# A change to a kernel

A Trainium2 kernel in Tile for eight cores. Each change is traced through the code before it is run; then its result is given, and at the end why.

## The inputs

From the reference program:

~~~python
kernel_name = 'mk_conv_preact_d2_conv_nchw512_ab1c07'
_drawn_inputs = setup_float32
def setup_float32(seed: int = 0):
    np.random.seed(seed)
    _w = jnp.asarray
    def _rec_inputs():
        import jax
        import jax.numpy as jnp
        _gk = jax.random.key(0)
        x = -0.0002928 + 1 * jax.random.normal(jax.random.fold_in(_gk, 1), (8, 512, 32, 32), jnp.float32)
        return x
    x = _rec_inputs()
    def _L0_conv_setup():
        import jax, jax.numpy as jnp
        import numpy as np
        DIM = 512
        NUM_HEADS = 8
        KEY_DIM = 64
        VALUE_DIM = 64
        key = jax.random.key(0)
        k1, k2, k3, k4, k5 = jax.random.split(key, 5)
        s = DIM ** (-0.5)
        x = jax.random.normal(k1, (8, DIM, 32, 32), dtype=jnp.float32)
        query_proj = jax.random.normal(k2, (NUM_HEADS, KEY_DIM, DIM), dtype=jnp.float32) * s
        key_proj = jax.random.normal(k3, (DIM, KEY_DIM), dtype=jnp.float32) * s
        value_proj = jax.random.normal(k4, (DIM, VALUE_DIM), dtype=jnp.float32) * s
        out_proj = jax.random.normal(k5, (DIM, NUM_HEADS, VALUE_DIM), dtype=jnp.float32) * s
        return {'x': x, 'query_proj': query_proj, 'key_proj': key_proj, 'value_proj': value_proj, 'out_proj': out_proj}
    _L0_conv_all = _L0_conv_setup()
    _L0_conv_in = {k: v for k, v in _L0_conv_all.items() if k in ('query_proj', 'key_proj', 'value_proj', 'out_proj', )}
    del _L0_conv_all
    def _L1_conv_setup():
        import jax, jax.numpy as jnp
        import numpy as np
        key = jax.random.key(0)
        k1, k2, k3, k4, k5 = jax.random.split(key, 5)
        B, Cin, H, W = (64, 512, 28, 28)
        Cout, Rout, Rin, KH, KW = (512, 128, 128, 3, 3)
        scale = 0.05
        return {'x': jax.random.normal(k1, (B, Cin, H, W), dtype=jnp.float32), 'first_factor': jax.random.normal(k2, (Rin, Cin), dtype=jnp.float32) * scale, 'core_tensor': jax.random.normal(k3, (Rout, Rin, KH, KW), dtype=jnp.float32) * scale, 'last_factor': jax.random.normal(k4, (Cout, Rout), dtype=jnp.float32) * scale, 'bias': jax.random.normal(k5, (Cout,), dtype=jnp.float32) * scale}
    _L1_conv_all = _L1_conv_setup()
    _L1_conv_in = {k: v for k, v in _L1_conv_all.items() if k in ('first_factor', 'core_tensor', 'last_factor', 'bias', )}
    del _L1_conv_all
    return {
        "x": x,
        "L0_conv_query_proj": _L0_conv_in["query_proj"],
        "L0_conv_key_proj": _L0_conv_in["key_proj"],
        "L0_conv_value_proj": _L0_conv_in["value_proj"],
        "L0_conv_out_proj": _L0_conv_in["out_proj"],
        "L1_conv_first_factor": _L1_conv_in["first_factor"],
        "L1_conv_core_tensor": _L1_conv_in["core_tensor"],
        "L1_conv_last_factor": _L1_conv_in["last_factor"],
        "L1_conv_bias": _L1_conv_in["bias"],
    }
def setup_float32(seed=0):
    import zlib
    import numpy as np
    out = dict(_drawn_inputs(seed))
    spreads = {}
    factors = {}
    for name, (base, spread) in spreads.items():
        noise = np.random.default_rng([zlib.crc32(name.encode()), seed]).standard_normal(out[name].shape)
        drawn = base * np.exp(spread * noise) if base else spread * noise
        out[name] = jnp.asarray(drawn.astype(out[name].dtype))
    for name, factor in factors.items():
        out[name] = (out[name] * factor).astype(out[name].dtype)
    return out
def setup_inputs():
    return {k: jnp.asarray(v).astype(jnp.bfloat16) for k, v in setup_float32(0).items()}
~~~

## The kernel

This version passes the check below.

~~~python
import numpy as np
from contextlib import ExitStack
import ml_dtypes
import concourse.bass as bass
import concourse.tile as tile
from concourse import mybir
from concourse.libnrt import (
    PhysicalAddress,
    get_dma_mask_from_physical,
    logical_to_physical_core_id,
)
F32 = mybir.dt.float32
BF16 = mybir.dt.bfloat16
ACT = mybir.ActivationFunctionType
ALU = mybir.AluOpType
def input_shard_spec():
    return {"x": (("core_a", "core_b", "hbm"), None, None, None)}
def kernel(tc: tile.TileContext, ins: dict, outs: list) -> None:
    nc = tc.nc
    out = outs[0]
    x = ins["x"][0].rearrange("(t p) h w -> p t (h w)", p=128)
    wq = ins["L0_conv_query_proj"].rearrange("h k d -> (h k) d").rearrange("(c p) d -> p c d", p=128)
    wk = ins["L0_conv_key_proj"].rearrange("(t p) k -> p t k", p=128)
    wv = ins["L0_conv_value_proj"].rearrange("(t p) k -> p t k", p=128)
    wo = ins["L0_conv_out_proj"].rearrange("d h v -> d (h v)").rearrange("(t p) e -> p t e", p=128)
    ff = ins["L1_conv_first_factor"]
    core = ins["L1_conv_core_tensor"].rearrange("p q a b -> p q (a b)")
    lf = ins["L1_conv_last_factor"].rearrange("(t p) r -> p t r", p=128)
    bias = ins["L1_conv_bias"].rearrange("(t p) -> p t", p=128)
    ident_np = np.eye(128, dtype=np.float32).astype(ml_dtypes.bfloat16)
    group_np = np.kron(np.eye(8), np.full((16, 16), 1.0 / 16)).astype(np.float32)
    ident_d = nc.inline_tensor(ident_np, name="ident_c")
    group_d = nc.inline_tensor(group_np, name="group_c")
    with (
        tc.tile_pool(name="const", bufs=1) as cp,
        tc.tile_pool(name="pp", bufs=3) as pp,
        tc.tile_pool(name="small", bufs=4) as sp,
        tc.tile_pool(name="psM", bufs=2, space=bass.MemoryType.PSUM) as psM,
        ExitStack() as tail_pools,
    ):
        loop_pools = ExitStack()
        psS = loop_pools.enter_context(tc.tile_pool(name="psS", bufs=2, space=bass.MemoryType.PSUM))
        psO = loop_pools.enter_context(tc.tile_pool(name="psO", bufs=1, space=bass.MemoryType.PSUM))
        fixed = tc.manual_schedule(
            engines={mybir.EngineType.PE, mybir.EngineType.Activation, mybir.EngineType.DVE}
        )
        fixed.__enter__()
        res = cp.tile([128, 8, 2, 2, 2, 512], BF16, name="res")
        collective = tc.collective(replica_groups=[list(range(8))], shared_outs=[res[:]], sems=8)
        cc_ = collective.__enter__()
        x_sb = cp.tile([128, 4, 1024], BF16, name="x_sb")
        for t in (0, 2):
            nc.sync.dma_start(out=x_sb[:, t, :], in_=x[:, t, :])
            nc.scalar.dma_start(out=x_sb[:, t + 1, :], in_=x[:, t + 1, :])
        nc.scalar.preload_act_table_set("natural_log_exp_and_others")
        group = cp.tile([128, 128], F32, name="group")
        nc.sync.dma_start(out=group[:], in_=group_d[:, :])
        ident = cp.tile([128, 128], BF16, name="ident")
        nc.sync.dma_start(out=ident[:], in_=ident_d[:, :])
        wq_n = cp.tile([128, 4, 512], BF16, name="wq_n")
        for cols in (slice(0, 256), slice(256, 512)):
            nc.sync.dma_start(out=wq_n[:, :, cols], in_=wq[:, :, cols])
        wkk = cp.tile([128, 4, 128], BF16, name="wkk")
        nc.sync.dma_start(out=wkk[:, :, 0:64], in_=wk)
        wv_n = cp.tile([128, 4, 64], BF16, name="wv_n")
        nc.sync.dma_start(out=wv_n[:], in_=wv)
        wo_n = cp.tile([128, 4, 512], BF16, name="wo_n")
        nc.sync.dma_start(out=wo_n[:], in_=wo)
        ff_n = cp.tile([128, 512], BF16, name="ff_n")
        nc.sync.dma_start(out=ff_n[:], in_=ff[:, :])
        lf_n = cp.tile([128, 4, 128], BF16, name="lf_n")
        nc.sync.dma_start(out=lf_n[:], in_=lf)
        core_n = cp.tile([128, 128, 9], BF16, name="core_n")
        nc.sync.dma_start(out=core_n[:], in_=core)
        bias_b = cp.tile([128, 4], BF16, name="bias_b")
        with nc.allow_non_contiguous_dma(reason="512 bias words"):
            nc.sync.dma_start(out=bias_b[:], in_=bias)
        warm = cp.tile([128, 512], BF16, name="warm")
        nc.vector.memset(warm[:], 0.0)
        pw = psM.tile([128, 512], F32, name="pw", tag="m")
        def keep_warm(k):
            for _ in range(k):
                nc.tensor.matmul(pw[:], lhsT=warm[:, 0:128], rhs=warm[:], start=True, stop=True)
        eps = cp.tile([128, 1], F32, name="eps")
        nc.vector.memset(eps[:], 1e-5)
        v_sb = cp.tile([128, 8, 65], BF16, name="v_sb")
        nc.gpsimd.memset(v_sb[:, :, 64:65], 1.0)
        half_group = cp.tile([128, 128], F32, name="half_group")
        nc.gpsimd.tensor_scalar(out=half_group[:], in0=group[:], scalar1=0.5, scalar2=None, op0=ALU.mult)
        rpad = cp.tile([128, 34, 34], BF16, name="rpad")
        nc.gpsimd.memset(rpad[:], 0.0)
        nc.gpsimd.tensor_copy(out=wkk[:, :, 64:128], in_=wkk[:, :, 0:64])
        bias_sb = cp.tile([128, 4], F32, name="bias_sb")
        nc.gpsimd.tensor_copy(out=bias_sb[:], in_=bias_b[:])
        def stats_dve(st, pieces, name):
            bn = sp.tile([128, len(pieces), 6], F32, name="bn_" + name)
            for j, piece in enumerate(pieces):
                nc.vector.bn_stats(out=bn[:, j, :], in_=piece)
            nc.vector.bn_aggr(out=st, in_=bn[:])
            nc.vector.scalar_tensor_tensor(
                out=st[:, 1:2], in0=st[:, 0:1], scalar=st[:, 0:1], in1=st[:, 1:2], op0=ALU.mult, op1=ALU.add
            )
        def stats_act(st, src, copy, name):
            junk = pp.tile([128, 1024], BF16, name="junk", bufs=2)
            n = src.shape[-1]
            nc.scalar.activation(
                out=junk[:, 0:n], in_=src, func=ACT.Square, scale=1.0 / 32.0, accum_out=st[:, 1:2]
            )
            if copy is None:
                junk = pp.tile([128, 1024], BF16, name="junk", bufs=2)
                nc.scalar.activation(
                    out=junk[:, 0:n], in_=src, func=ACT.Copy, scale=1.0 / 1024.0, accum_out=st[:, 0:1]
                )
            else:
                nc.scalar.activation(out=copy, in_=src, func=ACT.Copy, accum_out=st[:, 0:1])
        def variance(ps, k, name):
            var = sp.tile([128, k], F32, name="var_" + name)
            for i in range(k):
                nc.vector.tensor_scalar(
                    out=var[:, i:i + 1], in0=ps[:, i, 0:1], scalar1=ps[:, i, 0:1], scalar2=ps[:, i, 1:2],
                    op0=ALU.mult, op1=ALU.subtract,
                )
            mean = sp.tile([128, k], F32, name="mean_" + name)
            nc.vector.tensor_copy(out=mean[:], in_=ps[:, :, 0])
            return mean, var
        def inverse_deviation(var, k, name):
            scale = sp.tile([128, k], F32, name="scale_" + name)
            nc.scalar.activation(out=scale[:], in_=var[:], func=ACT.Ln, scale=-1.0, bias=eps[:])
            nc.scalar.activation(out=scale[:], in_=scale[:], func=ACT.Exp, scale=-0.5)
            return scale
        def normalise(out, src, mean, scale):
            nc.vector.tensor_scalar(out=out, in0=src, scalar1=mean, scalar2=scale, op0=ALU.subtract, op1=ALU.mult)
        stats1 = cp.tile([128, 4, 2], F32, name="stats1")
        stats1b = cp.tile([128, 2], F32, name="stats1b")
        stats_act(stats1[:, 1, :], x_sb[:, 1, :], None, "a")
        stats_act(stats1b, x_sb[:, 3, 512:1024], None, "a")
        stats_dve(stats1[:, 0, :], [x_sb[:, 0, 0:512], x_sb[:, 0, 512:1024]], "a")
        stats_dve(stats1[:, 2, :], [x_sb[:, 2, 0:512], x_sb[:, 2, 512:1024]], "a")
        stats_dve(stats1[:, 3, :], [x_sb[:, 3, 0:512]], "a3")
        wqT = cp.tile([128, 4, 512], BF16, name="wqT")
        woT = cp.tile([128, 4, 512], BF16, name="woT")
        ffT = cp.tile([128, 4, 128], BF16, name="ffT")
        lfT = cp.tile([128, 4, 128], BF16, name="lfT")
        coreT = cp.tile([128, 9, 128], BF16, name="coreT")
        keep_warm(17)
        pq16 = psS.tile([128, 4, 512], BF16, name="ps")
        def transpose_wq(t):
            for c in range(4):
                nc.tensor.transpose(pq16[:, t, c * 128:(c + 1) * 128], wq_n[:, c, t * 128:(t + 1) * 128], ident[:])
        for t in range(2):
            transpose_wq(t)
        ps1 = psM.tile([128, 4, 2], F32, name="ps1", tag="m")
        nc.tensor.matmul(ps1[:, 0:3, :], lhsT=group[:], rhs=stats1[:, 0:3, :], start=True, stop=True)
        nc.tensor.matmul(ps1[:, 3, :], lhsT=group[:], rhs=stats1b[:], start=True, stop=False)
        nc.tensor.matmul(ps1[:, 3, :], lhsT=half_group[:], rhs=stats1[:, 3, :], start=False, stop=True)
        for t in range(2):
            nc.scalar.copy(out=wqT[:, t, :], in_=pq16[:, t, :])
        mean1, var1 = variance(ps1, 4, "a")
        scale1 = inverse_deviation(var1, 4, "a")
        for t in range(2, 4):
            transpose_wq(t)
        nc.scalar.copy(out=wqT[:, 2:4, :], in_=pq16[:, 2:4, :])
        keep_warm(3)
        xn = cp.tile([128, 4, 1024], BF16, name="xn")
        for t in range(4):
            normalise(xn[:, t, 0:512], x_sb[:, t, 0:512], mean1[:, t:t + 1], scale1[:, t:t + 1])
        ones = cp.tile([128, 1], F32, name="ones")
        nc.gpsimd.memset(ones[:], 1.0)
        good = cp.tile([128, 2, 4], F32, name="good")
        nc.gpsimd.memset(good[:], 0.0)
        kk = cp.tile([128, 1024], BF16, name="kk")
        q_sb = cp.tile([128, 4, 1024], BF16, name="q_sb")
        shift = cp.tile([128, 1], F32, name="shift")
        mean_x = sp.tile([128, 4], F32, name="mean_x")
        nc.gpsimd.tensor_copy(out=mean_x[:, 0:3], in_=stats1[:, 0:3, 0])
        nc.gpsimd.tensor_scalar(
            out=mean_x[:, 3:4], in0=stats1[:, 3, 0:1], scalar1=0.5, scalar2=stats1b[:, 0:1], op0=ALU.mult, op1=ALU.add
        )
        nc.gpsimd.tensor_tensor(out=mean_x[:], in0=mean_x[:], in1=mean1[:], op=ALU.subtract)
        mean_xn = sp.tile([128, 4], BF16, name="mean_xn")
        nc.gpsimd.tensor_tensor(out=mean_xn[:], in0=mean_x[:], in1=scale1[:], op=ALU.mult)
        early = psS.tile([128, 2, 512], F32, name="ps")
        def project_key_mean():
            for t in range(4):
                nc.tensor.matmul(
                    early[:, 0, 0:1], lhsT=wkk[:, t, :], rhs=mean_xn[:, t:t + 1], start=t == 0, stop=t == 3
                )
            nc.scalar.activation(out=shift[:], in_=early[:, 0, 0:1], func=ACT.Copy, scale=-1.0)
        def project_k(j):
            pk = psM.tile([128, 512], F32, name="pk", tag="m")
            for t in range(4):
                nc.tensor.matmul(pk[:], lhsT=wkk[:, t, :], rhs=xn[:, t, j * 512:(j + 1) * 512], start=t == 0, stop=t == 3)
                if t < 3:
                    yield
            if j == 0:
                nc.scalar.activation(out=kk[:, 0:256], in_=pk[:, 0:256], func=ACT.Identity, bias=shift[:])
            first = 256 if j == 0 else 0
            nc.vector.tensor_scalar(
                out=kk[:, j * 512 + first:(j + 1) * 512], in0=pk[:, first:512], scalar1=shift[:], scalar2=None,
                op0=ALU.add,
            )
        def project_q_pair(g, u):
            pq = psM.tile([128, 2, 256], F32, name="pq", tag="m")
            cols = slice(u * 256, (u + 1) * 256)
            for i in range(2):
                for t in range(4):
                    c = 2 * g + i
                    nc.tensor.matmul(
                        pq[:, i, :], lhsT=wqT[:, t, c * 128:(c + 1) * 128], rhs=xn[:, t, cols],
                        start=t == 0, stop=t == 3,
                    )
                    if t % 2 == 1 and (i, t) != (1, 3):
                        yield
            nc.vector.tensor_copy(out=q_sb[:, 2 * g:2 * g + 2, cols], in_=pq[:])
        def project_first_q():
            for c in range(2):
                pq = psM.tile([128, 256], F32, name="pq0", tag="m") if c == 0 else early[:, 1, 0:256]
                for t in range(4):
                    nc.tensor.matmul(
                        pq[:], lhsT=wqT[:, t, c * 128:(c + 1) * 128], rhs=xn[:, t, 0:256], start=t == 0, stop=t == 3
                    )
                if c == 0:
                    nc.scalar.copy(out=q_sb[:, c, 0:256], in_=pq[:])
                else:
                    nc.vector.tensor_copy(out=q_sb[:, c, 0:256], in_=pq[:])
        def project_q(c, j):
            pq = psM.tile([128, 512], F32, name="pqj", tag="m")
            for t in range(4):
                nc.tensor.matmul(
                    pq[:], lhsT=wqT[:, t, c * 128:(c + 1) * 128], rhs=xn[:, t, j * 512:(j + 1) * 512],
                    start=t == 0, stop=t == 3,
                )
                if t < 3:
                    yield
            nc.vector.tensor_copy(out=q_sb[:, c, j * 512:(j + 1) * 512], in_=pq[:])
        def project_v(half):
            pv = psM.tile([128, 4, 64], F32, name="pv", tag="m")
            for i in range(4):
                m = half * 4 + i
                for t in range(4):
                    nc.tensor.matmul(
                        pv[:, i, :], lhsT=xn[:, t, m * 128:(m + 1) * 128], rhs=wv_n[:, t, :],
                        start=t == 0, stop=t == 3,
                    )
                if i == 1:
                    yield
            nc.vector.tensor_copy(out=v_sb[:, half * 4:half * 4 + 4, 0:64], in_=pv[:])
        def run(gen):
            for _ in gen:
                pass
        def factor_weights(turned, part):
            pt = psM.tile([128, 4, 128], BF16, name="ptw", tag="m")
            for t in range(4):
                nc.tensor.transpose(pt[:, t, :], part(t), ident[:])
            nc.vector.tensor_copy(out=turned[:], in_=pt[:])
            return
            yield
        def conv_weights(part):
            first = part * 3
            pt = psM.tile([128, 3, 128], BF16, name="ptc", tag="m")
            for i in range(3):
                nc.tensor.transpose(pt[:, i, :], core_n[:, :, first + i], ident[:])
            nc.vector.tensor_copy(out=coreT[:, first:first + 3, :], in_=pt[:])
            return
            yield
        x1 = cp.tile([128, 4, 1024], BF16, name="x1")
        xn2 = cp.tile([128, 4, 1024], BF16, name="xn2")
        stats2 = cp.tile([128, 4, 2], F32, name="stats2")
        steps = [(u, g, m) for u in range(4) for g in range(2) for m in range(8)]
        scores = {}
        now = 0
        def emit_scores(s):
            u, g, m = s
            ps = psS.tile([128, 2, 512], F32, name="ps")
            for cc in range(2):
                for e in range(2):
                    nc.tensor.matmul(
                        ps[:, e, cc * 256:(cc + 1) * 256],
                        lhsT=kk[e * 64:(e + 1) * 64, m * 128:(m + 1) * 128],
                        rhs=q_sb[e * 64:(e + 1) * 64, 2 * g + cc, u * 256:(u + 1) * 256], start=True, stop=True,
                    )
            scores[s] = ps
        def transpose_o(o_sb, oT, g):
            pt = psM.tile([128, 512], BF16, name="pto", tag="m")
            for cc in range(2):
                for i in range(2):
                    nc.tensor.transpose(
                        pt[:, (cc * 2 + i) * 128:(cc * 2 + i + 1) * 128],
                        o_sb[:, cc * 2 + i, :, :].rearrange("p e v -> p (e v)"), ident[:]
                    )
            nc.vector.tensor_copy(out=oT[:, 2 * g:2 * g + 2, :].rearrange("p c n -> p (c n)"), in_=pt[:])
            return
            yield
        def project_out(oT, u, par):
            px = psM.tile([128, 512], F32, name="px", tag="m")
            for c in range(4):
                nc.tensor.matmul(px[:], lhsT=oT[:, c, par::2], rhs=woT[:, c, :], start=c == 0, stop=c == 3)
                if c < 3:
                    yield
            cols = slice(par * 512, (par + 1) * 512)
            nc.vector.tensor_tensor(out=x1[:, u, cols], in0=px[:], in1=x_sb[:, u, cols], op=ALU.add)
            if par == 1:
                stats_dve(stats2[:, u, :], [x1[:, u, 0:512], x1[:, u, 512:1024]], "b")
                if u < 2:
                    add_extra(norm2(u), now + 2, now + 6)
        def norm2(u):
            ps = psM.tile([128, 1, 2], F32, name="ps2", tag="m")
            nc.tensor.matmul(ps[:, 0, :], lhsT=group[:], rhs=stats2[:, u, :], start=True, stop=True)
            mean2, var2 = variance(ps, 1, "b")
            def rest():
                scale2 = inverse_deviation(var2, 1, "b")
                normalise(xn2[:, u, :], x1[:, u, :], mean2[:, 0:1], scale2[:, 0:1])
            side.setdefault(now + 2, []).append(rest)
            return
            yield
        queue = []
        side = {}
        ended = [-1, -1]
        def add_extra(gen, ready, soft, hard=10000):
            queue.append([False, ready, soft, hard, gen])
        def run_extras(n, budget):
            while queue:
                due = any(item[3] <= n for item in queue)
                if budget <= 0 and not due:
                    return
                items = [item for item in queue if item[0]]
                if not items:
                    items = [item for item in queue if item[1] <= n]
                    if not due and ended[-2] >= n:
                        return
                if not items:
                    return
                item = min(items, key=lambda it: (it[3] > n, it[2]))
                item[0] = True
                budget -= 1
                if next(item[4], "end") == "end":
                    queue.remove(item)
                    ended.append(n)
        project_key_mean()
        run(project_k(0))
        project_first_q()
        for t in range(4):
            normalise(xn[:, t, 512:1024], x_sb[:, t, 512:1024], mean1[:, t:t + 1], scale1[:, t:t + 1])
        def evacuate_wo(c):
            nc.vector.tensor_copy(out=woT[:, c, :], in_=po16[:, c, :])
        po16 = psO.tile([128, 4, 512], BF16, name="po")
        for c in range(4):
            for t in range(4):
                nc.tensor.transpose(po16[:, c, t * 128:(t + 1) * 128], wo_n[:, t, c * 128:(c + 1) * 128], ident[:])
        for c in range(4):
            side.setdefault(1 + c, []).append(lambda c=c: evacuate_wo(c))
        emit_scores(steps[0])
        emit_scores(steps[1])
        run(project_k(1))
        add_extra(project_q_pair(1, 0), 0, 3, 4)
        add_extra(project_v(0), 0, 5, 5)
        add_extra(project_v(1), 0, 6, 6)
        add_extra(project_q_pair(0, 1), 0, 10, 12)
        add_extra(project_q_pair(1, 1), 0, 16, 20)
        for c in range(4):
            add_extra(project_q(c, 1), 0, (23, 25, 27, 29)[c], 28 if c < 2 else 36)
        for part in range(3):
            add_extra(conv_weights(part), 0, (44, 48, 52)[part])
        add_extra(factor_weights(ffT, lambda t: ff_n[:, t * 128:(t + 1) * 128]), 0, 40)
        add_extra(factor_weights(lfT, lambda t: lf_n[:, t, :]), 0, 42)
        outputs = {}
        def divide(po, o_sb, first, count):
            po4 = po[:, :, 0:260].rearrange("p e (i v) -> p e i v", v=65)
            nc.vector.tensor_tensor(
                out=o_sb[:, first:first + count].rearrange("p i e v -> p e i v"),
                in0=po4[:, :, first:first + count, 0:64],
                in1=rec_of[id(po)][:, :, first:first + count].unsqueeze(3).to_broadcast([128, 2, count, 64]),
                op=ALU.mult,
            )
        rec_of = {}
        quad_out = []
        def reciprocals(po):
            po4 = po[:, :, 0:260].rearrange("p e (i v) -> p e i v", v=65)
            rec = sp.tile([128, 2, 4], F32, name="rec")
            nc.vector.reciprocal(out=rec[:], in_=po4[:, :, :, 64])
            rec_of[id(po)] = rec
            nc.vector.scalar_tensor_tensor(
                out=good[:], in0=po4[:, :, :, 64], scalar=1e30, in1=good[:], op0=ALU.is_le, op1=ALU.add
            )
        def finish_quad(u, g, n):
            po = outputs.pop((u, g))
            reciprocals(po)
            o_sb = pp.tile([128, 4, 2, 64], BF16, name="o_sb", bufs=2)
            divide(po, o_sb, 0, 4)
            if g == 0:
                outputs[u] = pp.tile([128, 4, 256], BF16, name="oT", bufs=2)
            oT = outputs[u]
            if u == 3:
                quad_out.append(o_sb)
                return
            add_extra(transpose_o(o_sb, oT, g), n + 2, n + 8)
            if g == 1:
                add_extra(project_out(oT, u, 0), n + 3, n + (24 if u < 2 else 6))
                add_extra(project_out(oT, u, 1), n + 3, n + (25 if u < 2 else 7))
        def accumulate(step, half, p, first, last):
            u, g, m = step
            if first:
                outputs[u, g] = psO.tile([128, 2, 512], F32, name="po")
            po = outputs[u, g]
            for i in range(4):
                for r in range(2):
                    e = half ^ r
                    rows = slice(r * 64, (r + 1) * 64)
                    nc.tensor.matmul(
                        po[:, e, i * 65:(i + 1) * 65], lhsT=p[rows, e, i * 128:(i + 1) * 128], rhs=v_sb[rows, m, :],
                        start=first and i == 0, stop=last and i == 3, skip_group_check=True,
                    )
        def accumulate_whole(step, p):
            u, g, m = step
            if m == 0:
                outputs[u, g] = psO.tile([128, 2, 512], F32, name="po")
            po = outputs[u, g]
            for e in range(2):
                for i in range(4):
                    nc.tensor.matmul(
                        po[:, e, i * 65:(i + 1) * 65], lhsT=p[:, e, i * 128:(i + 1) * 128], rhs=v_sb[:, m, :],
                        start=m == 0 and i == 0, stop=m == 7 and i == 3, skip_group_check=True,
                    )
        halved = 7
        plan = {}
        for quad in range(8):
            base = 8 * quad
            own = steps[base:base + 8]
            if quad < halved:
                first = quad % 2
                order = [(base + 7, first, range(0, 4)), (base + 8, first, range(4, 8)),
                         (base + 11, 1 - first, range(0, 4)), (base + 12, 1 - first, range(4, 8))]
                for phase, half, ms in order:
                    plan.setdefault(phase, []).extend((own[m], half) for m in ms)
            else:
                for m in range(8):
                    plan.setdefault(base + max(m, 5), []).append((own[m], None))
        probs = {}
        for n in range(len(steps)):
            now = n
            s = steps[n]
            p = pp.tile([128, 2, 512], BF16, name="p", bufs=14)
            nc.scalar.activation(out=p[:], in_=scores.pop(s)[:], func=ACT.Exp)
            probs[s] = p
            for fn in side.pop(n, ()):
                fn()
            if n + 2 < len(steps):
                emit_scores(steps[n + 2])
            for step, half in plan.get(n, ()):
                u, g, m = step
                if half is None:
                    accumulate_whole(step, probs.pop(step))
                    finished = m == 7
                else:
                    second = half != (2 * u + g) % 2
                    accumulate(step, half, probs[step], m == 0 and not second, m == 7 and second)
                    if second:
                        probs.pop(step)
                    finished = m == 7 and second
                if finished and n < len(steps) - 1:
                    finish_quad(u, g, n)
            if n == 61:
                run_extras(1000, 1000)
                assert not queue
            elif n < 7 or n % 8 in (1, 2, 5, 6):
                run_extras(n, 2)
            elif n in (59, 60):
                run_extras(n, 1)
            if n == 62:
                oT = outputs[3]
                pt = psS.tile([128, 2, 1024], BF16, name="ps")
                for i in range(4):
                    nc.tensor.transpose(
                        pt[:, 0, i * 128:(i + 1) * 128], quad_out[0][:, i].rearrange("p e v -> p (e v)"), ident[:]
                    )
                nc.vector.tensor_copy(out=oT[:, 0:2, :].rearrange("p c n -> p (c n)"), in_=pt[:, 0, 0:512])
            if n == 62:
                px3 = [psM.tile([128, 512], F32, name="px3", tag="m") for _ in range(2)]
                for par in range(2):
                    nc.tensor.matmul(
                        px3[par][:], lhsT=ident[:], rhs=x_sb[:, 3, par * 512:(par + 1) * 512], start=True, stop=False
                    )
        assert not queue and not probs and not side
        po = outputs.pop((3, 1))
        oT = outputs.pop(3)
        reciprocals(po)
        o_sb = pp.tile([128, 4, 2, 64], BF16, name="o_sb", bufs=2)
        divide(po, o_sb, 0, 2)
        divide(po, o_sb, 2, 2)
        loop_pools.close()
        psT = tail_pools.enter_context(tc.tile_pool(name="psT", bufs=4, space=bass.MemoryType.PSUM))
        def bank(dtype=F32):
            return psT.tile([128, 2048 // mybir.dt.size(dtype)], dtype, name="bank")
        def r_part(pr, j, t):
            nc.tensor.matmul(
                pr[j][:], lhsT=ffT[:, t, :], rhs=xn2[:, t, j * 512:(j + 1) * 512], start=t == 0, stop=t >= 2,
                skip_group_check=t == 3,
            )
        def out_part(par, c):
            nc.tensor.matmul(px3[par][:], lhsT=oT[:, c, par::2], rhs=woT[:, c, :], start=False, stop=c == 3)
        def group_mean(pairs, name):
            ps = bank()
            for i, (weights, st) in enumerate(pairs):
                nc.tensor.matmul(ps[:, 0:2], lhsT=weights[:], rhs=st, start=i == 0, stop=i == len(pairs) - 1)
            return variance(ps[:, 0:2].unsqueeze(1), 1, name)
        for c in range(2):
            out_part(0, c)
        turned = []
        for cc in range(2):
            turned.append(bank(BF16))
            for i in range(2):
                nc.tensor.transpose(
                    turned[cc][:, i * 128:(i + 1) * 128],
                    o_sb[:, cc * 2 + i, :, :].rearrange("p e v -> p (e v)"), ident[:]
                )
        for c in range(2):
            out_part(1, c)
        nc.scalar.copy(out=oT[:, 2, :], in_=turned[0][:, 0:256])
        nc.vector.tensor_copy(out=oT[:, 3, :], in_=turned[1][:, 0:256])
        mean_2, var_2 = group_mean([(group, stats2[:, 2, :])], "u")
        scale_2 = inverse_deviation(var_2, 1, "u")
        ps_good = bank()
        nc.tensor.matmul(ps_good[0:1, 0:8], lhsT=ones[:], rhs=good[:].rearrange("p e i -> p (e i)"), start=True, stop=True)
        rows_good = sp.tile([1, 1], F32, name="rows_good")
        nc.vector.tensor_reduce(out=rows_good[:], in_=ps_good[0:1, 0:8], axis=mybir.AxisListType.X, op=ALU.add)
        unsafe = cp.tile([1, 1], mybir.dt.int32, name="unsafe")
        nc.vector.tensor_scalar(out=unsafe[:], in0=rows_good[:], scalar1=8192.0, scalar2=None, op0=ALU.is_lt)
        for par in range(2):
            for c in (2, 3):
                out_part(par, c)
        tail_a = sp.tile([128, 2], F32, name="tail_a")
        tail_b = sp.tile([128, 2], F32, name="tail_b")
        stats_act(tail_a, px3[0][:], None, "t")
        normalise(xn2[:, 2, :], x1[:, 2, :], mean_2[:, 0:1], scale_2[:, 0:1])
        stats_dve(tail_b, [px3[1][:]], "t")
        nc.scalar.copy(out=x1[:, 3, 0:512], in_=px3[0][:])
        pr = [psT.tile([128, 512], F32, name="pr", bufs=2) for _ in range(2)]
        for j in range(2):
            for t in range(2):
                r_part(pr, j, t)
        mean2, var2 = group_mean([(group, tail_a[:]), (half_group, tail_b[:])], "t")
        for j in range(2):
            r_part(pr, j, 2)
        dummy = bank()
        for _ in range(3):
            nc.tensor.matmul(dummy[:], lhsT=warm[:, 0:128], rhs=warm[:], start=True, stop=True)
        nc.vector.tensor_copy(out=x1[:, 3, 512:1024], in_=px3[1][:])
        scale2 = inverse_deviation(var2, 1, "t")
        for j in range(2):
            cols = slice(j * 512, (j + 1) * 512)
            normalise(xn2[:, 3, cols], x1[:, 3, cols], mean2[:, 0:1], scale2[:, 0:1])
        y_sb = cp.tile([128, 1024], BF16, name="y_sb")
        mine = [[cp.tile([128, 2, 512], BF16, name=f"mine{j}{h}") for h in range(2)] for j in range(2)]
        def residual(j):
            pz = []
            for d in range(4):
                pz.append(bank())
                nc.tensor.matmul(
                    pz[d][:], lhsT=ident[:], rhs=x1[:, d, j * 512:(j + 1) * 512], start=True, stop=False
                )
            return pz
        def convolve(j):
            py = psM.tile([128, 512], F32, name="py", tag="m")
            for a in range(9):
                dy, dx = a // 3, a % 3
                nc.tensor.matmul(
                    py[:], lhsT=coreT[:, a, :], rhs=rpad[:, 16 * j + dy:16 * j + dy + 16, dx:dx + 32],
                    start=a == 0, stop=a == 8,
                )
            nc.scalar.copy(out=y_sb[:, j * 512:(j + 1) * 512], in_=py[:])
        def last_factor(j, pz):
            cols = slice(j * 512, (j + 1) * 512)
            for d in range(4):
                nc.tensor.matmul(pz[d][:], lhsT=lfT[:, d, :], rhs=y_sb[:, cols], start=False, stop=True)
                dst = mine[j][d // 2][:, d % 2, :]
                if d % 2 == 0:
                    nc.vector.tensor_scalar(
                        out=dst, in0=pz[d][:], scalar1=bias_sb[:, d:d + 1], scalar2=None, op0=ALU.add
                    )
                else:
                    nc.scalar.activation(out=dst, in_=pz[d][:], func=ACT.Identity, bias=bias_sb[:, d:d + 1])
        def factored_convolution(pr):
            for j in range(2):
                r_part(pr, j, 3)
            nc.vector.tensor_copy(out=rpad[:, 1:17, 1:33], in_=pr[0][:].rearrange("p (a b) -> p a b", b=32))
            nc.scalar.copy(out=rpad[:, 17:33, 1:33], in_=pr[1][:].rearrange("p (a b) -> p a b", b=32))
            pz = residual(0)
            convolve(0)
            last_factor(0, pz)
            convolve(1)
            pz = residual(1)
            last_factor(1, pz)
        redo = nc.values_load(unsafe[0:1, 0:1], min_val=0, max_val=1)
        fixed.__exit__(None, None, None)
        with tc.If(redo != 0, preferred_fallthrough_block=False):
            with tc.For_i(0, 4096, 128) as at:
                q_rows = pp.tile([128, 128], BF16, name="q_rows", bufs=1)
                nc.vector.tensor_copy(out=q_rows[:], in_=q_sb[:].rearrange("p c n -> p (c n)")[:, bass.ds(at, 128)])
                o_rows = pp.tile([128, 2, 64], BF16, name="o_rows", bufs=1)
                for e in range(2):
                    rows = slice(e * 64, e * 64 + 64)
                    halves = [bank(), bank()]
                    top = sp.tile([128, 3], F32, name="top")
                    for j in range(2):
                        nc.tensor.matmul(
                            halves[j][:], lhsT=q_rows[rows, :], rhs=kk[rows, j * 512:(j + 1) * 512],
                            start=True, stop=True,
                        )
                        nc.vector.tensor_reduce(
                            out=top[:, j:j + 1], in_=halves[j][:], axis=mybir.AxisListType.X, op=ALU.max
                        )
                    nc.vector.tensor_scalar(
                        out=top[:, 2:3], in0=top[:, 0:1], scalar1=top[:, 1:2], scalar2=-1.0, op0=ALU.max, op1=ALU.mult
                    )
                    p_row = pp.tile([128, 1024], BF16, name="p_row", bufs=1)
                    for j in range(2):
                        nc.scalar.activation(
                            out=p_row[:, j * 512:(j + 1) * 512], in_=halves[j][:], func=ACT.Exp, bias=top[:, 2:3]
                        )
                    turned_p = bank(BF16)
                    for m in range(8):
                        nc.tensor.transpose(
                            turned_p[:, m * 128:(m + 1) * 128], p_row[:, m * 128:(m + 1) * 128], ident[:]
                        )
                    p_col = pp.tile([128, 1024], BF16, name="p_col", bufs=1)
                    nc.vector.tensor_copy(out=p_col[:], in_=turned_p[:])
                    po_row = bank()
                    for m in range(8):
                        nc.tensor.matmul(
                            po_row[:, 0:65], lhsT=p_col[:, m * 128:(m + 1) * 128], rhs=v_sb[:, m, :],
                            start=m == 0, stop=m == 7,
                        )
                    rec_row = sp.tile([128, 1], F32, name="rec_row")
                    nc.vector.reciprocal(out=rec_row[:], in_=po_row[:, 64:65])
                    nc.vector.tensor_scalar(
                        out=o_rows[:, e, :], in0=po_row[:, 0:64], scalar1=rec_row[:, 0:1], scalar2=None, op0=ALU.mult
                    )
                turned_o = bank(BF16)
                nc.tensor.transpose(turned_o[:, 0:128], o_rows[:].rearrange("p e v -> p (e v)"), ident[:])
                nc.vector.tensor_copy(
                    out=xn[:].rearrange("p c n -> p (c n)")[:, bass.ds(at, 128)], in_=turned_o[:, 0:128]
                )
            for u in range(4):
                for par in range(2):
                    px = bank()
                    for c in range(4):
                        nc.tensor.matmul(
                            px[:], lhsT=xn[:, c, u * 256 + par:(u + 1) * 256:2], rhs=woT[:, c, :],
                            start=c == 0, stop=c == 3,
                        )
                    cols = slice(par * 512, (par + 1) * 512)
                    nc.vector.tensor_tensor(out=x1[:, u, cols], in0=px[:], in1=x_sb[:, u, cols], op=ALU.add)
                stats_dve(stats2[:, u, :], [x1[:, u, 0:512], x1[:, u, 512:1024]], "b")
                mean_f, var_f = group_mean([(group, stats2[:, u, :])], "f")
                scale_f = inverse_deviation(var_f, 1, "f")
                normalise(xn2[:, u, :], x1[:, u, :], mean_f[:, 0:1], scale_f[:, 0:1])
            for t in range(3):
                r_part(pr, 0, t)
                r_part(pr, 1, t)
        fixed = tc.manual_schedule(
            engines={mybir.EngineType.PE, mybir.EngineType.Activation, mybir.EngineType.DVE}
        )
        fixed.__enter__()
        factored_convolution(pr)
        fixed.__exit__(None, None, None)
        groups = {"own": (1,), "across": (4, 5), "beside": (2, 3), "corner": (6, 7)}
        sems = {}
        for g, ranks in groups.items():
            for j in range(2):
                sems[g, j] = cc_.sems[len(sems)]
        group_of = {r: g for g, ranks in groups.items() for r in ranks}
        for j, h in ((0, 0), (0, 1), (1, 0), (1, 1)):
            for arm in tc.SwitchCoreId([mybir.EngineType.Pool, mybir.EngineType.SP], n=256):
                rank = arm.logical % 8
                base = arm.logical - rank
                phys0 = logical_to_physical_core_id(base, arm.node_id_4)
                if rank:
                    pa = PhysicalAddress.from_phys(phys0)
                    cc_.remote_dma(
                        res[:, rank, j, h], mine[j][h][:], remote_sem=sems[group_of[rank], j], pid=pa.pnc,
                        routing_id=pa.rid, dma_engine_mask=get_dma_mask_from_physical(arm.pa.phys, phys0),
                    )
                    continue
                def store(engine, r, j, first, count, src):
                    engine.dma_start(
                        out=out[r, first * 128:(first + count) * 128, 16 * j:16 * j + 16].rearrange(
                            "(d p) h w -> p d (h w)", p=128
                        ),
                        in_=src,
                    )
                def receive(engine, g, j):
                    ranks = groups[g]
                    count = sum(
                        get_dma_mask_from_physical(
                            logical_to_physical_core_id(base + r, arm.node_id_4), phys0
                        ).bit_count()
                        for r in ranks
                    )
                    cc_.wait_inc(sems[g, j], 2 * count, acquire=[res[:, ranks[0]:ranks[-1] + 1, j]])
                    for r in ranks:
                        store(engine, r, j, 0, 4, res[:, r, j].rearrange("p h d n -> p (h d) n"))
                if (j, h) == (0, 0):
                    cc_.wait_entry_barrier(synchronizes=[res[:]])
                store(nc.sync, 0, j, 2 * h, 2, mine[j][h][:])
                if (j, h) == (0, 1):
                    receive(nc.sync, "own", 0)
                if (j, h) == (1, 1):
                    receive(nc.sync, "across", 0)
                    receive(nc.gpsimd, "beside", 0)
                    receive(nc.sync, "own", 1)
                    receive(nc.gpsimd, "corner", 0)
                    receive(nc.sync, "across", 1)
                    receive(nc.gpsimd, "beside", 1)
                    receive(nc.gpsimd, "corner", 1)
        collective.__exit__(None, None, None)
~~~

## The check

Each version is built for the chip and then run in the instruction-level simulator with its race detector on. The run must end, and the outputs must be finite and agree with the reference within bounds. A version can fail by a data race, a semaphore race, a deadlock, NaN or inf, wrong values, a read of memory that it has not written, or a refusal by the build. The simulator fills memory that was never written with NaN and refuses most reads of bytes that still belong to an earlier tile. Tile gives a tile its slot at its first write; tiles of one tag take their slots in the order in which the code first writes them, while other ready work may be reordered; a deadlock over slots is found when the kernel is built.

## Change 1, to the kernel above

~~~diff
--- before.py
+++ after.py
@@ -114,14 +114,18 @@
             else:
                 nc.scalar.activation(out=copy, in_=src, func=ACT.Copy, accum_out=st[:, 0:1])
         def variance(ps, k, name):
+            mean = sp.tile([128, k], F32, name="mean_" + name)
             var = sp.tile([128, k], F32, name="var_" + name)
-            for i in range(k):
+            if k == 1:
                 nc.vector.tensor_scalar(
-                    out=var[:, i:i + 1], in0=ps[:, i, 0:1], scalar1=ps[:, i, 0:1], scalar2=ps[:, i, 1:2],
+                    out=var[:], in0=ps[:, 0, 0:1], scalar1=ps[:, 0, 0:1], scalar2=ps[:, 0, 1:2],
                     op0=ALU.mult, op1=ALU.subtract,
                 )
-            mean = sp.tile([128, k], F32, name="mean_" + name)
-            nc.vector.tensor_copy(out=mean[:], in_=ps[:, :, 0])
+                nc.vector.tensor_copy(out=mean[:], in_=ps[:, :, 0])
+            else:
+                nc.vector.tensor_copy(out=mean[:], in_=ps[:, :, 0])
+                nc.vector.tensor_tensor(out=var[:], in0=mean[:], in1=mean[:], op=ALU.mult)
+                nc.vector.tensor_tensor(out=var[:], in0=var[:], in1=ps[:, :, 1], op=ALU.subtract)
             return mean, var
         def inverse_deviation(var, k, name):
             scale = sp.tile([128, k], F32, name="scale_" + name)
@@ -139,8 +143,8 @@
         stats_dve(stats1[:, 3, :], [x_sb[:, 3, 0:512]], "a3")
         wqT = cp.tile([128, 4, 512], BF16, name="wqT")
         woT = cp.tile([128, 4, 512], BF16, name="woT")
-        ffT = cp.tile([128, 4, 128], BF16, name="ffT")
-        lfT = cp.tile([128, 4, 128], BF16, name="lfT")
+        ffT = cp.tile([128, 512], BF16, name="ffT")
+        lfT = cp.tile([128, 512], BF16, name="lfT")
         coreT = cp.tile([128, 9, 128], BF16, name="coreT")
         keep_warm(17)
         pq16 = psS.tile([128, 4, 512], BF16, name="ps")
@@ -162,8 +166,11 @@
         nc.scalar.copy(out=wqT[:, 2:4, :], in_=pq16[:, 2:4, :])
         keep_warm(3)
         xn = cp.tile([128, 4, 1024], BF16, name="xn")
-        for t in range(4):
-            normalise(xn[:, t, 0:512], x_sb[:, t, 0:512], mean1[:, t:t + 1], scale1[:, t:t + 1])
+        def normalise_x(cols):
+            for t in range(4):
+                normalise(xn[:, t, cols], x_sb[:, t, cols], mean1[:, t:t + 1], scale1[:, t:t + 1])
+        normalise_x(slice(0, 256))
+        normalise_x(slice(256, 512))
         ones = cp.tile([128, 1], F32, name="ones")
         nc.gpsimd.memset(ones[:], 1.0)
         good = cp.tile([128, 2, 4], F32, name="good")
@@ -186,19 +193,18 @@
                     early[:, 0, 0:1], lhsT=wkk[:, t, :], rhs=mean_xn[:, t:t + 1], start=t == 0, stop=t == 3
                 )
             nc.scalar.activation(out=shift[:], in_=early[:, 0, 0:1], func=ACT.Copy, scale=-1.0)
-        def project_k(j):
-            pk = psM.tile([128, 512], F32, name="pk", tag="m")
+        def project_k(first, end):
+            pk = psM.tile([128, end - first], F32, name="pk", tag="m")
             for t in range(4):
-                nc.tensor.matmul(pk[:], lhsT=wkk[:, t, :], rhs=xn[:, t, j * 512:(j + 1) * 512], start=t == 0, stop=t == 3)
+                nc.tensor.matmul(pk[:], lhsT=wkk[:, t, :], rhs=xn[:, t, first:end], start=t == 0, stop=t == 3)
                 if t < 3:
                     yield
-            if j == 0:
-                nc.scalar.activation(out=kk[:, 0:256], in_=pk[:, 0:256], func=ACT.Identity, bias=shift[:])
-            first = 256 if j == 0 else 0
-            nc.vector.tensor_scalar(
-                out=kk[:, j * 512 + first:(j + 1) * 512], in0=pk[:, first:512], scalar1=shift[:], scalar2=None,
-                op0=ALU.add,
-            )
+            if first == 0:
+                nc.scalar.activation(out=kk[:, first:end], in_=pk[:], func=ACT.Identity, bias=shift[:])
+            else:
+                nc.vector.tensor_scalar(
+                    out=kk[:, first:end], in0=pk[:], scalar1=shift[:], scalar2=None, op0=ALU.add
+                )
         def project_q_pair(g, u):
             pq = psM.tile([128, 2, 256], F32, name="pq", tag="m")
             cols = slice(u * 256, (u + 1) * 256)
@@ -248,11 +254,11 @@
         def run(gen):
             for _ in gen:
                 pass
-        def factor_weights(turned, part):
-            pt = psM.tile([128, 4, 128], BF16, name="ptw", tag="m")
-            for t in range(4):
-                nc.tensor.transpose(pt[:, t, :], part(t), ident[:])
-            nc.vector.tensor_copy(out=turned[:], in_=pt[:])
+        def turn_weights(turned, parts):
+            pt = psM.tile([128, 512], BF16, name="ptw", tag="m")
+            for t, part in enumerate(parts):
+                nc.tensor.transpose(pt[:, t * 128:(t + 1) * 128], part, ident[:])
+            nc.vector.tensor_copy(out=turned, in_=pt[:])
             return
             yield
         def conv_weights(part):
@@ -318,40 +324,34 @@
         ended = [-1, -1]
         def add_extra(gen, ready, soft, hard=10000):
             queue.append([False, ready, soft, hard, gen])
-        def run_extras(n, budget):
+        def run_extras(n, room):
+            used = 0.0
             while queue:
                 due = any(item[3] <= n for item in queue)
-                if budget <= 0 and not due:
-                    return
+                if used + piece > room and not due:
+                    return used
                 items = [item for item in queue if item[0]]
                 if not items:
                     items = [item for item in queue if item[1] <= n]
                     if not due and ended[-2] >= n:
-                        return
+                        return used
                 if not items:
-                    return
+                    return used
                 item = min(items, key=lambda it: (it[3] > n, it[2]))
                 item[0] = True
-                budget -= 1
+                used += piece
                 if next(item[4], "end") == "end":
                     queue.remove(item)
                     ended.append(n)
+            return used
         project_key_mean()
-        run(project_k(0))
+        run(project_k(0, 256))
         project_first_q()
-        for t in range(4):
-            normalise(xn[:, t, 512:1024], x_sb[:, t, 512:1024], mean1[:, t:t + 1], scale1[:, t:t + 1])
-        def evacuate_wo(c):
-            nc.vector.tensor_copy(out=woT[:, c, :], in_=po16[:, c, :])
-        po16 = psO.tile([128, 4, 512], BF16, name="po")
-        for c in range(4):
-            for t in range(4):
-                nc.tensor.transpose(po16[:, c, t * 128:(t + 1) * 128], wo_n[:, t, c * 128:(c + 1) * 128], ident[:])
-        for c in range(4):
-            side.setdefault(1 + c, []).append(lambda c=c: evacuate_wo(c))
+        run(project_k(256, 512))
+        normalise_x(slice(512, 1024))
         emit_scores(steps[0])
         emit_scores(steps[1])
-        run(project_k(1))
+        run(project_k(512, 1024))
         add_extra(project_q_pair(1, 0), 0, 3, 4)
         add_extra(project_v(0), 0, 5, 5)
         add_extra(project_v(1), 0, 6, 6)
@@ -361,8 +361,11 @@
             add_extra(project_q(c, 1), 0, (23, 25, 27, 29)[c], 28 if c < 2 else 36)
         for part in range(3):
             add_extra(conv_weights(part), 0, (44, 48, 52)[part])
-        add_extra(factor_weights(ffT, lambda t: ff_n[:, t * 128:(t + 1) * 128]), 0, 40)
-        add_extra(factor_weights(lfT, lambda t: lf_n[:, t, :]), 0, 42)
+        for c in range(4):
+            columns = slice(c * 128, (c + 1) * 128)
+            add_extra(turn_weights(woT[:, c, :], [wo_n[:, t, columns] for t in range(4)]), 0, 13 + c)
+        add_extra(turn_weights(ffT[:], [ff_n[:, t * 128:(t + 1) * 128] for t in range(4)]), 0, 40)
+        add_extra(turn_weights(lfT[:], [lf_n[:, t, :] for t in range(4)]), 0, 42)
         outputs = {}
         def divide(po, o_sb, first, count):
             po4 = po[:, :, 0:260].rearrange("p e (i v) -> p e i v", v=65)
@@ -435,6 +438,9 @@
             else:
                 for m in range(8):
                     plan.setdefault(base + max(m, 5), []).append((own[m], None))
+        exp_time, score_time, switch_time, half_time, latency, piece = 0.904, 0.26, 0.105, 0.133, 0.2, 0.265
+        pe = 2 * score_time + 1.2
+        exp_end = [score_time + latency + exp_time, score_time + latency + 2 * exp_time]
         probs = {}
         for n in range(len(steps)):
             now = n
@@ -446,6 +452,8 @@
                 fn()
             if n + 2 < len(steps):
                 emit_scores(steps[n + 2])
+                pe = max(pe, exp_end[n] + latency / 2) + score_time
+                exp_end.append(max(exp_end[n + 1], pe + latency) + exp_time)
             for step, half in plan.get(n, ()):
                 u, g, m = step
                 if half is None:
@@ -459,13 +467,16 @@
                     finished = m == 7 and second
                 if finished and n < len(steps) - 1:
                     finish_quad(u, g, n)
+            pe += half_time / 2 * sum(1 if half is not None else 2 for _, half in plan.get(n, ()))
             if n == 61:
-                run_extras(1000, 1000)
+                run_extras(20000, 0.0)
                 assert not queue
-            elif n < 7 or n % 8 in (1, 2, 5, 6):
-                run_extras(n, 2)
-            elif n in (59, 60):
-                run_extras(n, 1)
+            elif n < 59:
+                room = exp_end[n + 2] - score_time - latency - 2 * switch_time - pe
+                used = run_extras(n, room if n < 7 or room > 3 * piece else 0.0)
+                pe += used + 2 * switch_time * (used > 0)
+            elif n < 61:
+                run_extras(n, piece)
             if n == 62:
                 oT = outputs[3]
                 pt = psS.tile([128, 2, 1024], BF16, name="ps")
@@ -493,7 +504,7 @@
             return psT.tile([128, 2048 // mybir.dt.size(dtype)], dtype, name="bank")
         def r_part(pr, j, t):
             nc.tensor.matmul(
-                pr[j][:], lhsT=ffT[:, t, :], rhs=xn2[:, t, j * 512:(j + 1) * 512], start=t == 0, stop=t >= 2,
+                pr[j][:], lhsT=ffT[:, t * 128:(t + 1) * 128], rhs=xn2[:, t, j * 512:(j + 1) * 512], start=t == 0, stop=t >= 2,
                 skip_group_check=t == 3,
             )
         def out_part(par, c):
@@ -571,7 +582,7 @@
         def last_factor(j, pz):
             cols = slice(j * 512, (j + 1) * 512)
             for d in range(4):
-                nc.tensor.matmul(pz[d][:], lhsT=lfT[:, d, :], rhs=y_sb[:, cols], start=False, stop=True)
+                nc.tensor.matmul(pz[d][:], lhsT=lfT[:, d * 128:(d + 1) * 128], rhs=y_sb[:, cols], start=False, stop=True)
                 dst = mine[j][d // 2][:, d % 2, :]
                 if d % 2 == 0:
                     nc.vector.tensor_scalar(
~~~

### Trace

1. Hunks in diff order.
- `variance`: `mean` is declared first, and k=4 uses two `tensor_tensor` operations. It touches the `sp` tiles and `ps1`.
- `ffT`, `lfT`: shape `[128, 512]` instead of `[128, 4, 128]`.
- `normalise_x`: columns 0:256, 256:512, later 512:1024 of `xn`.
- `project_k(first, end)`: writes `kk`, using `psM` tag "m".
- `turn_weights` replaces `factor_weights` and now also fills `woT`. `po16` in `psO` and the `evacuate_wo` side entries go.
- `run_extras(n, room)`: a time budget instead of a count.
- Startup order: k(0,256), first q, k(256,512), normalise, scores 0 and 1, k(512,1024).
- Four new extras for `woT`, soft 13..16.
- Loop model `pe`, `exp_end`, and the new gate on `run_extras`.
- Slices in `r_part` and `last_factor`.

2. `variance`, k=4. `mean` is copied from `ps[:, :, 0]`, `var` is mean squared, then `var` minus `ps[:, :, 1]`. The second operation has one SBUF and one PSUM input, and the Trainium skill (PSUM) allows VectorE at most one tensor input from PSUM. The sign matches the old mult/subtract, and `scale=-1.0` in Ln still fits. With k=1 both tiles are written before return. Closed.

3. Layouts. `turn_weights` writes `pt[:, t*128:...]` from `wo_n[:, t, columns]`, and the list is built eagerly, so `columns` is not late-bound. Chunk c of `woT` equals the old content. `ffT[:, t*128:...]` and `lfT[:, d*128:...]` are the old planes flattened. Closed.

4. Startup. Does `project_k(0, 256)` read only written columns of `xn`? `normalise_x(slice(0, 256))` precedes it. Scores 0 and 1 need `kk` columns 0:256 and `q_sb[:, 0:2, 0:256]`, both written earlier. `psM` turns over pw, ps1, pk, pq0, pk, each evacuated by an operation ahead of the next need. `psS` holds `pq16` and `early`, both read before scores 0 and 1 need their slots. Closed.

5. Is `woT` filled before `project_out`? Its soft values 13..16 are below `project_out`'s 44 and up, and its ready value is 0, so the min picks it first. Closed as far as the order between those two goes.

6. The new gate: `room if n < 7 or room > 3 * piece else 0.0`, with `3 * piece` = 0.795. Write E for `exp_end[n]`. When exp is the bound, `pe` = E + 0.1 + 0.26 = E + 0.36 after the scores, and `exp_end[n+2]` = E + 1.808. Then room = 1.808 − 0.26 − 0.2 − 0.21 − 0.36 = 0.778, less 0.0665 for each half accumulated. That is below 0.795. In the steady state, then, can any extra run? Only when due by `hard`, or when an earlier burst widened a gap between exps. The trips have to be run.

7. Trips 0..6, with `pe` starting at 1.72, `exp_end` 1.364 and 2.268.
- n=0: pe 1.98, room 0.522, one piece of `project_q_pair(1, 0)`; pe 2.455.
- n=1: pe 2.715, room 0.691, two pieces; pe 3.455.
- n=2: pe 3.715, room 0.595, the pair ends and v(0) begins; pe 4.455.
- n=3: room 0.499, v(0) ends; pe 5.19.
- n=4: room 0.668, v(1) done; pe 6.19.
- n=5: room 0.572, two pieces of `project_q_pair(0, 1)`.
- n=6: room 0.476, its third piece; pe 7.925.
The first 8 score groups and `v_sb` are in time.

8. Trips 7..19.
- n=7: pe 8.185 + 0.266, `exp_end[9]` 9.5, room 0.379, so nothing.
- n=8: room 0.512, nothing. n=9 and 10: 0.778, nothing. n=11: nothing.
- n=12: `plan` ends quad 0, so `finish_quad(0, 0)` writes the first `o_sb` and queues its `transpose_o` (ready 14, soft 20, hard 10000). The last piece of `project_q_pair(0, 1)` is due (hard 12) and runs. Nothing else is due, and it returns.
- n=13: pe 13.573, `exp_end[15]` 14.924, room 0.681, nothing.
- n=14..19: at most 0.778, nothing.

9. Trip 20. `finish_quad(0, 1)` writes the second `o_sb`. `project_q_pair(1, 1)` is due: four pieces, 1.06 + 0.21. With E = `exp_end[20]`, pe = E + 0.626 + 1.27 = E + 1.896.
n=21: pe E + 2.156, which is late, so `exp_end[23]` = E + 3.26; room 0.434, nothing.
n=22: pe E + 2.416, `exp_end[24]` = E + 4.164, room 1.078 > 0.795, so extras run. The smallest softs are `woT` chunk 0 (13) and chunk 1 (14). After both, `ended[-2] >= n` holds (22 >= 22) and it returns. `transpose_o` of quad 0 (soft 20) still waits behind chunks 2 and 3.

10. Trips 23..27. n=23: pe E + 3.156 becomes E + 3.62, plus 0.266; `exp_end[25]` E + 5.068; room 0.512. The gaps are 0.904 again, so n=24..27 give at most 0.778. No extra runs, and neither `o_sb` has had a reader emitted.

11. Trip 28. `plan` ends quad 2, and `finish_quad(1, 0)` is called before `run_extras`. It does `o_sb = pp.tile([128, 4, 2, 64], BF16, name="o_sb", bufs=2)` and `divide(po, o_sb, 0, 4)`. This is the third `o_sb`, and the two slots belong to quads 0 and 1. Their only readers are the transposes in `transpose_o`, still queued. So the DVE multiply waits for a PE transpose that comes later in the code.

12. Could PE run ahead and reach that transpose? PE, Activation and DVE are under `tc.manual_schedule`, and the old code's fixed turns show the written order is meant to hold there. At n=28 `project_q(0, 1)` and `project_q(1, 1)` are due (hard 28). Each takes a `psM` slot ("m", bufs 2), and their evacuations are DVE copies placed behind the blocked multiply. Any later "m" tile, `pto` of `transpose_o` included, then finds both slots held. `po` of the next quad, with `psO` bufs=1, also needs that multiply to release. The cycle is closed: multiply → `o_sb` slot → transpose → `psM` slot → DVE copy → multiply. Reordering inside the tag is not available, since first writes follow code order.

13. Later places, briefly. u=2 has `project_out` soft 58/59 below its last `transpose_o` soft 60. Were the kernel to get that far with this starved queue, `run_extras(20000, 0.0)` at n=61 would read `oT` chunks 2 and 3 before they are written. That comes after the slot cycle.

14. Weighing: the slot cycle at n=28 follows from constants in the code and does not depend on timing at run time. It is met while the schedule and slots are being laid out, before any simulated read. The unwritten `oT` ranks second. The expected failure is a deadlock over the `o_sb` and `psM` slots, found at build.

Verdict before the run: it deadlocks (chance of passing: 4 in 100).

### Result

The version deadlocked.

~~~text
concourse.bass_interp.DeadlockException: Deadlock detected!
Tile o_sb_996 (needed by I-997, InstTensorTensor from kernel.py::372) is waiting for a slot of tag 'o_sb' (without tag= or offset=, a tile's tag is its name) of pool 'pp' (bufs=2); all of that tag's slots are held by o_sb_590, o_sb_784.
If the tiles on a line above must be live at the same time, raise bufs= for their tag or give some of them another tag.
Core 0, ins I-1004, InstTensorCopy from kernel.py::241 deadlocked waiting for instruction I-997, InstTensorTensor from kernel.py::372 to start in instruction I-1004
Core 0, ins I-1010, InstTensorCopy from kernel.py::241 deadlocked waiting for instruction I-1004, InstTensorCopy from kernel.py::241 to start in instruction I-1010
Core 0, ins I-1021, InstMatmult from kernel.py::283 deadlocked waiting for instruction I-1004, InstTensorCopy from kernel.py::241 to complete in instruction I-1021
Core 0, ins I-1022, InstMatmult from kernel.py::283 deadlocked waiting for instruction I-1004, InstTensorCopy from kernel.py::241 to complete in instruction I-1022
Core 0, ins I-1022, InstMatmult from kernel.py::283 deadlocked waiting for instruction I-1021, InstMatmult from kernel.py::283 to start in instruction I-1022
Core 0, ins I-1023, InstMatmult from kernel.py::283 deadlocked waiting for instruction I-1021, InstMatmult from kernel.py::283 to start in instruction I-1023
Core 0, ins I-1024, InstMatmult from kernel.py::283 deadlocked waiting for instruction I-10
~~~

## Trying a fix

Steps 6 to 11 found it: `o_sb_996` is the third `o_sb`; `o_sb_590` and `o_sb_784` await transposes that the gate starves. A repair can reopen the gate at steady room 0.778. Step 13's slip, `project_out` soft 58 before `transpose_o` soft 60, needs mending too.

~~~diff
--- before.py
+++ after.py
@@ -397,5 +397,5 @@
                 quad_out.append(o_sb)
                 return
-            add_extra(transpose_o(o_sb, oT, g), n + 2, n + 8)
+            add_extra(transpose_o(o_sb, oT, g), n + 2, n + 5)
             if g == 1:
                 add_extra(project_out(oT, u, 0), n + 3, n + (24 if u < 2 else 6))
@@ -474,5 +474,5 @@
             elif n < 59:
                 room = exp_end[n + 2] - score_time - latency - 2 * switch_time - pe
-                used = run_extras(n, room if n < 7 or room > 3 * piece else 0.0)
+                used = run_extras(n, room if n < 7 or room > 2 * piece else 0.0)
                 pe += used + 2 * switch_time * (used > 0)
             elif n < 61:
~~~

Above 0.53 the gate admits two pieces at `n % 8` in (1, 2, 5, 6). The six transposes then fall at trips 17, 26, 34, 38, 49 and 57, each before its `o_sb` slot is reused. Soft 57 precedes `project_out`'s 58. `project_out` of u = 0 ends at 46, before the third `oT` is written. The leftovers drain at 61, and `norm2(1)` normalises at 63. A hidden fault in the reordered startup remains the main risk. Chance of passing: 88 in 100.

The patched version passed the check.

The pass confirms that the gate and the soft value together cure the fault; the patched version was not run on a chip. Neither hunk was run alone, so replay alone shows that the soft value had to fall: with `n + 8` and the new gate, trip 57 would start `project_out` (soft 58) before `transpose_o` (soft 60). The patch gives up the change's wider threshold, which held extras back until more than three pieces fitted. No hard limit is added, so the order still rests on the model's constants. A hard value on `transpose_o` is another place to mend.

## Why change 1 failed

The rule: while both slots of a tag are held, its next tile waits for the last use of an older one, and under `tc.manual_schedule` that use must not come later in an order that waits for the new write. In the passing kernel, `n % 8 in (1, 2, 5, 6)` with a budget of 2 kept the queue moving, whatever the modelled room.

On a chip. The build stops while the instructions are being ordered, so no program exists and nothing reaches a chip.

The trace in hindsight. The verdict was right. Steps 6 to 11 decided it: 0.778 against 0.795, the single opening at n = 22, and the third `o_sb` at n = 28. Step 4 is loose in one word: `pw` is not evacuated, since nothing reads it; its last use is the matmuls of `keep_warm(3)`, which come before `pk` needs the slot.

Step 12 closes the cycle through `psM` slots. The printed lines show another link, matmuls I-1021 and I-1022 waiting for the copy I-1004, which the trace did not name; the `psM` link is not in the printed part.

The result settles that PE cannot run ahead to the transposes. Step 13's unwritten `oT` was not run. The patched version avoids that order: for the quad ending at 52, the transpose's soft value is 57, below 58 and 59.

To carry over. To check a change that alters the gate that runs queued work, replay it with its constants through every tile that exceeds `bufs`, not just the first, and check each time that the last use freeing a slot is issued before that write, or at least does not wait, directly or through an engine's fixed order, for anything behind that write.
